# A change to a kernel

A Trainium2 kernel in raw Bass. Each change is traced through the code before it is run; then its result is given, and at the end why.

## The reference

~~~python
import numpy as np
import jax
import jax.numpy as jnp
def _softmax(x, axis=-1):
    return jax.nn.softmax(x, axis=axis)
def _gelu(x):
    return jax.nn.gelu(x, approximate=True)
def _silu(x):
    return jax.nn.silu(x)
def _sigmoid(x):
    return jax.nn.sigmoid(x)
def _layernorm(x, axis=-1, eps=1e-05):
    m = jnp.mean(x, axis=axis, keepdims=True)
    v = jnp.var(x, axis=axis, keepdims=True)
    return (x - m) / jnp.sqrt(v + eps)
def _scatter_add(tgt, idx, src, axis=0):
    return tgt.at[idx].add(src)
def _segment_sum(src, seg, n):
    return jax.ops.segment_sum(src, seg, n)
kernel_name = 'mk_flamingo_gated_d1_seqx_r2_9d30e7'
def setup_inputs(seed: int=0):
    np.random.seed(seed)
    _w = jnp.asarray
    def _rec_inputs():
        import jax
        import jax.numpy as jnp
        _rk = jax.random.key(seed)
        x = 0.5 + 0.2887 * jax.random.normal(jax.random.fold_in(_rk, 1), (4, 1024, 1024), jnp.float32)
        _lenS = 1024 - jax.random.randint(jax.random.fold_in(_rk, 7), (4,), 0, max(1, 1024 // 4) + 1, jnp.int32)
        _lenS2 = 1024 - jax.random.randint(jax.random.fold_in(_rk, 8), (4,), 0, max(1, 1024 // 4) + 1, jnp.int32)
        _ctx_512P = jax.random.normal(jax.random.fold_in(_rk, 11), (4, 16, 256), jnp.float32)
        _ctx_512c = jax.random.dirichlet(jax.random.fold_in(_rk, 511), 0.3 * jnp.ones((16,), jnp.float32), (4, 1024))
        _ctx_512t = jnp.einsum('bsk,bkd->bsd', _ctx_512c, _ctx_512P)
        _ctx_512t = _ctx_512t * jax.lax.rsqrt(jnp.mean(jnp.square(_ctx_512t)) + 1e-12) * 0.953939
        ctx_512 = 7.22013e-05 + 1.00017 * (_ctx_512t + 0.3 * jax.random.normal(jax.random.fold_in(_rk, 611), (4, 1024, 256), jnp.float32))
        _g = jax.random.normal(jax.random.fold_in(_rk, 9001), (2, 1), jnp.float32)
        _g = jnp.sign(_g) * jnp.maximum(jnp.abs(_g), 1.0) + (_g == 0) * 1.0
        g_xattn = _g[0]
        g_ffn = _g[1]
        return (x, ctx_512, g_xattn, g_ffn)
    x, ctx_512, g_xattn, g_ffn = _rec_inputs()
    def _L0_xattn_setup():
        import jax, jax.numpy as jnp
        import numpy as np
        P_ASEM = 0.6
        key = jax.random.key(seed)
        k1, k2, k3 = jax.random.split(key, 3)
        B, N, D = (8, 1024, 256)
        x = jax.random.normal(k1, (B, N, D), dtype=jnp.float32)
        adj = jax.random.uniform(k2, (B, N, N), dtype=jnp.float32)
        bound = 1.0 / np.sqrt(2 * D)
        W = jax.random.uniform(k3, (1, 2 * D), dtype=jnp.float32, minval=-bound, maxval=bound)
        b = jnp.zeros((1,), dtype=jnp.float32)
        return {'x': x, 'adj': adj, 'W': W, 'b': b}
    _L0_xattn_all = _L0_xattn_setup()
    _L0_xattn_in = {k: v for k, v in _L0_xattn_all.items() if k in ('W', 'b')}
    del _L0_xattn_all
    def _L0_ffn_setup():
        import jax, jax.numpy as jnp
        import numpy as np
        B, S, H, E = (4, 1024, 1024, 8)
        key = jax.random.key(seed)
        k_x, k_wg, k_w, k_b = jax.random.split(key, 4)
        x = jax.random.normal(k_x, (B, S, H), dtype=jnp.float32)
        wg = jax.random.normal(k_wg, (H, E), dtype=jnp.float32) * (1.0 / np.sqrt(H))
        W = jax.random.normal(k_w, (E, H, H), dtype=jnp.float32) * (1.0 / np.sqrt(H))
        b = jax.random.normal(k_b, (E, H), dtype=jnp.float32) * 0.01
        return {'x': x, 'wg': wg, 'W': W, 'b': b}
    _L0_ffn_all = _L0_ffn_setup()
    _L0_ffn_in = {k: v for k, v in _L0_ffn_all.items() if k in ('wg', 'W', 'b')}
    del _L0_ffn_all
    return {'x': x, 'ctx_512': ctx_512, 'g_xattn': g_xattn, 'g_ffn': g_ffn, 'L0_xattn_W': _L0_xattn_in['W'], 'L0_xattn_b': _L0_xattn_in['b'], 'L0_ffn_wg': _L0_ffn_in['wg'], 'L0_ffn_W': _L0_ffn_in['W'], 'L0_ffn_b': _L0_ffn_in['b']}
def reference(x, ctx_512, g_xattn, g_ffn, L0_xattn_W, L0_xattn_b, L0_ffn_wg, L0_ffn_W, L0_ffn_b):
    import jax
    import jax.numpy as jnp
    def _L0_xattn_ref(x, adj, W, b):
        import jax, jax.numpy as jnp
        import numpy as np
        P_ASEM = 0.6
        D = x.shape[-1]
        Wi = W[:, :D]
        Wj = W[:, D:]
        si = jnp.einsum('bnd,d->bn', x, Wi[0])
        sj = jnp.einsum('bnd,d->bn', x, Wj[0])
        xij = jax.nn.sigmoid(si[:, :, None] + sj[:, None, :] + b[0])
        return P_ASEM * xij + (1.0 - P_ASEM) * adj
    def _L0_ffn_ref(x, wg, W, b):
        import jax, jax.numpy as jnp
        import numpy as np
        B, S, H, E = (4, 1024, 1024, 8)
        Bv, Sv, Hv = x.shape
        Ev = W.shape[0]
        xt = x.reshape(-1, Hv)
        logits = xt @ wg
        probs = jax.nn.softmax(logits, axis=-1)
        idx = jnp.argmax(probs, axis=-1)
        gate = jnp.take_along_axis(probs, idx[:, None], axis=1)
        onehot = jax.nn.one_hot(idx, Ev, dtype=x.dtype)
        expert_out = jnp.einsum('nh,eoh->neo', xt, W) + b[None, :, :]
        combine = onehot * gate
        out = jnp.einsum('ne,neo->no', combine, expert_out)
        return out.reshape(Bv, Sv, Hv)
    x = x + jnp.tanh(g_xattn[0]) * _L0_xattn_ref(ctx_512, _layernorm(x, axis=-1), L0_xattn_W, L0_xattn_b)
    x = x + jnp.tanh(g_ffn[0]) * _L0_ffn_ref(_layernorm(x, axis=-1), L0_ffn_wg, L0_ffn_W, L0_ffn_b)
    return x
_drawn_inputs = setup_inputs
def setup_inputs(seed=0):
    import zlib
    import numpy as np
    out = dict(_drawn_inputs(seed))
    spreads = {}
    factors = {'L0_ffn_b': 8.0}
    for name, (base, spread) in spreads.items():
        noise = np.random.default_rng([zlib.crc32(name.encode()), seed]).standard_normal(out[name].shape)
        drawn = base * np.exp(spread * noise) if base else spread * noise
        out[name] = jnp.asarray(drawn.astype(out[name].dtype))
    for name, factor in factors.items():
        out[name] = (out[name] * factor).astype(out[name].dtype)
    return out
~~~

## The kernel

This version passes the check below. Parts that the changes do not touch are left out, as marked.

~~~python
from contextlib import ExitStack
import numpy as np
import concourse.bass as bass
from concourse import mybir
P = 128
F32 = mybir.dt.float32
F32R = mybir.dt.float32r
BF16 = mybir.dt.bfloat16
U32 = mybir.dt.uint32
I32 = mybir.dt.int32
ALU = mybir.AluOpType
ACT = mybir.ActivationFunctionType
AX = mybir.AxisListType
MIX = 0.6
EPS = 1e-5
def build(nc, x, ctx, g_xattn, g_ffn, mix_w, mix_b, wg, W, bias, out):
    B, S, H = x.shape
    D = ctx.shape[2]
    E = W.shape[0]
    N = B * S
    T = N // P
    K = H // P
    DC = D // P
    TB = S // P
    RING = 4
    assert (K, TB, DC) == (8, 8, 2) and T % RING == 0
    SLOTS = (N + E * (P - 1)) // P + 1
    assert SLOTS % RING == 0
    TAB = SLOTS + RING
    HALF = 512
    KH = K // 2
    G = 2 * K
    WP = 4
    NOBODY = 2 * N
    META = 4
    CG = 4
    NCG = T // CG
# ... lines 38 to 40 left out
    x1_rows = nc.dram_tensor("x1_rows", [N, H], F32, kind="Internal").ap()
    x1_t = x1_rows.rearrange("(b p c) h -> b c p h", b=B, c=TB)
    tok_rows = nc.dram_tensor("tok_rows", [N, META], F32, kind="Internal").ap()
    def tile_of(rows, t):
        return rows[bass.ds(t // TB, 1), bass.ds(t % TB, 1)].rearrange("b c p h -> (b c p) h")
    def group_of(rows, g):
        return rows[bass.ds(g // 2, 1), bass.ds(g % 2, 1)].rearrange("b a p h -> (b a p) h")
    w_blocks = W.rearrange("e (j p) h -> e j p h", p=P)
    st = ExitStack()
    with st:
        def sb(name, shape, dt=F32, where=st):
            return where.enter_context(nc.sbuf_tensor(name, shape, dt))
        def sem(name):
            return st.enter_context(nc.semaphore(name))
# ... lines 55 to 66 left out
            ctx_in = sb("ctx_in", [P, 2, CG * D], F32, zone1)
            ctx_tr = sb("ctx_tr", [P, CG, DC, P], F32, zone1)
            x1_tr = sb("x1_tr", [P, 2, K, P], F32, zone1)
# ... lines 70 to 77 left out
        with zone2:
# ... lines 79 to 81 left out
                x1 = sb("x1", [P, RING, H], F32, tiles_zone)
# ... lines 83 to 89 left out
            def sa(name, shape, dt=F32):
                return sb(name, shape, dt, zone2)
            ones = sa("ones", [P, P])
            ones_bf = sa("ones_bf", [P, P], BF16)
            rank_f = sa("rank_f", [P, P])
            rank_w = sa("rank_w", [P, P], BF16)
            wcol = sa("wcol", [P, 2 * DC])
            wj_bc = sa("wj_bc", [P, DC, P])
            gates = sa("gates", [P, 3])
            th = sa("th", [P, 2])
            c_sig = sa("c_sig", [P, 1])
            c_ln = sa("c_ln", [P, 1])
            half_b = sa("half_b", [P, 1])
            minus_half = sa("minus_half", [P, T])
            wg_sb = sa("wg_sb", [P, K, E])
            wg_mean = sa("wg_mean", [P, E])
            wg_c = sa("wg_c", [P, K, E])
            ln_raw = sa("ln_raw", [P, RING, 2, 6])
            ln_mv = sa("ln_mv", [P, RING, 2])
            ln_rs = sa("ln_rs", [P, RING, 4])
            ln_b = sa("ln_b", [P, RING])
            x1_raw = sa("x1_raw", [P, RING, 2, 6])
            si = sa("si", [P, T])
            lgt = sa("lgt", [E, 2, RING, P])
            mv_ring = sa("mv_ring", [P, RING, 2])
            x1_mv = sa("x1_mv", [P, T, 2])
            iota_lane = sa("iota_lane", [P, P])
            iota_slot = sa("iota_slot", [P, TAB])
            iota_full = sa("iota_full", [P, T])
# ... lines 119 to 145 left out
        bank = [st.enter_context(nc.psum_tensor(f"bank{i}", [P, HALF], F32)) for i in range(8)]
        out_ps = bank[0:2]
        xt_ps = bank[2:4]
        w_ps = bank[4:8]
        ctx_ps, sj_ps, lgt_ps, si_ps, mean_ps, lg_ps = bank[0:2], bank[4], bank[5], bank[6], bank[5], bank[7]
        rank_ps, total_ps = bank[0][:, 0:E * T], bank[0][:, E * T:2 * E * T]
        row_ps = bank[1]
        x_landed = [sem(f"x_landed{r}") for r in range(RING)]
        ctx_landed = [sem(f"ctx_landed{r}") for r in range(2)]
# ... lines 155 to 160 left out
        wcol_landed = sem("wcol_landed")
        wg_landed = sem("wg_landed")
# ... lines 163 to 169 left out
        tanh_ready = sem("tanh_ready")
        scales_ready = sem("scales_ready")
        wj_ready = sem("wj_ready")
        mean_ready = sem("mean_ready")
        wgc_ready = sem("wgc_ready")
        ctx_turned = sem("ctx_turned")
        ctx_copied = sem("ctx_copied")
        sj_summed = sem("sj_summed")
        sj_ready = sem("sj_ready")
        sig_ready = sem("sig_ready")
        raw_ready = sem("raw_ready")
        mv_ready = sem("mv_ready")
        lin_ready = sem("lin_ready")
        x1_ready = sem("x1_ready")
        raw1_ready = sem("raw1_ready")
        mv1_ready = sem("mv1_ready")
        mv_kept = sem("mv_kept")
        x1_turned = sem("x1_turned")
        x1_copied = sem("x1_copied")
        lgt_summed = sem("lgt_summed")
        lgt_copied = sem("lgt_copied")
        logits_ready = sem("logits_ready")
        iotas_ready = sem("iotas_ready")
        onehot_ready = sem("onehot_ready")
        less_max = sem("less_max")
        rstd_ready = sem("rstd_ready")
        scaled_ready = sem("scaled_ready")
        exp_ready = sem("exp_ready")
        gate_ready = sem("gate_ready")
# ... lines 199 to 216 left out
        LAST = T // RING - 1
        CTX_LOOPS = NCG - 2
        Q = T // 4
        W0_FIRST, W0_SECOND = 2, 4
        @block.sync
        def _(sp):
            for g in range(2):
                sp.dma_start(ctx_in[:, g, :], group_of(ctx_t, g)).then_inc(ctx_landed[g], 16)
            sp.dma_start(gates[:, 0:1], g_xattn.unsqueeze(0).to_broadcast([P, 1])).then_inc(gates_landed, 16)
            sp.dma_start(gates[:, 1:2], g_ffn.unsqueeze(0).to_broadcast([P, 1])).then_inc(gates_landed, 16)
            sp.dma_start(gates[:, 2:3], mix_b.unsqueeze(0).to_broadcast([P, 1])).then_inc(gates_landed, 16)
            with nc.allow_non_contiguous_dma(reason="512 weights, once, as columns"):
                sp.dma_start(wcol[:, :], mix_w.rearrange("a (c p) -> p (a c)", p=P)).then_inc(wcol_landed, 16)
            for r in range(RING):
                sp.dma_start(x_in[:, r, :], tile_of(x_t, r)).then_inc(x_landed[r], 16)
            sp.dma_start(wg_sb[:, :, :], wg.rearrange("(k p) e -> p k e", p=P)).then_inc(wg_landed, 16)
            sp.wait_ge(ctx_turned, 1)
            sp.dma_start(ctx_in[:, 0, :], group_of(ctx_t, 2)).then_inc(ctx_landed[0], 16)
            def tiles(i, ctx_par=None, more_x=True):
                for r in range(RING):
                    t = RING * i + r
                    sp.wait_ge(x1_ready, t + 1)
                    if more_x:
                        sp.dma_start(x_in[:, r, :], tile_of(x_t, t + RING)).then_inc(x_landed[r], 16)
                    sp.dma_start(tile_of(x1_t, t), x1[:, r, :]).then_inc(x1_stored[r], 16)
                    if r == 0 and ctx_par is not None:
                        sp.wait_ge(ctx_turned, i + 2)
                        sp.dma_start(ctx_in[:, ctx_par, :], group_of(ctx_t, i + 3)).then_inc(ctx_landed[ctx_par], 16)
                    if isinstance(i, int) and i >= LAST - 1:
                        j = RING * (i - LAST + 1) + r
                        sp.dma_start(w_raw[:, j, :], w_blocks[0, j]).then_inc(w_landed[j], 16)
            with sp.Fori(0, (NCG - 4) // 2) as ii:
                tiles(2 * ii, 1)
                tiles(2 * ii + 1, 0)
            tiles(NCG - 4, 1)
            for i in range(NCG - 3, LAST):
                tiles(i)
            tiles(LAST, more_x=False)
            sp.dma_start(bias_bc[:, 0, :], bias[0:1, :].to_broadcast([P, H])).then_inc(bias_landed, 16)
            sp.wait_ge(gate_ready, 1)
            sp.dma_start(tok_rows.rearrange("(b p c) m -> p b (c m)", b=B, c=TB),
                         tok[:, :, :].rearrange("p (b c) m -> p b (c m)", c=TB)).then_inc(tok_stored, 16)
            def load_weights(e):
                for j in range(K):
                    sp.wait_ge(w_turned, G * (e - 1) + 2 * j + 2)
                    sp.dma_start(w_raw[:, j, :], w_blocks[e, j]).then_inc(w_landed[j], 16)
            def load_bias(e):
                sp.wait_ge(w_lo_ready, G * e + 1)
                sp.dma_start(bias_bc[:, bass.ds(e % 2, 1), :].rearrange("p a h -> p (a h)"),
                             bias[bass.ds(e, 1), :].to_broadcast([P, H])).then_inc(bias_landed, 16)
            load_weights(1)
            with sp.Fori(1, E - 1) as e:
                load_bias(e)
                load_weights(e + 1)
            load_bias(E - 1)
        @block.gpsimd
        def _(pool):
            steps = [0]
            def link(ins):
                steps[0] += 1
                ins.then_inc(pool_step, 1)
                pool.wait_ge(pool_step, steps[0])
            nc.gpsimd.memset(minus_half[:, :], -0.5)
            link(nc.gpsimd.memset(ident[:, :], 0.0))
            link(nc.gpsimd.memset(ones[:, :], 1.0))
            link(nc.gpsimd.affine_select(out=ident[:, :], in_=ident[:, :], compare_op=ALU.not_equal, fill=1.0,
                                         base=0, pattern=[[-1, P]], channel_multiplier=1))
            nc.gpsimd.tensor_copy(ones_bf[:, :], ones[:, :])
            nc.gpsimd.memset(tok[:, :, :], 0.0)
            link(nc.gpsimd.affine_select(out=rank_f[:, :], in_=ones[:, :], compare_op=ALU.is_gt, fill=0.0,
                                         base=0, pattern=[[1, P]], channel_multiplier=-1))
            nc.gpsimd.tensor_scalar(rank_w[:, :], rank_f[:, :], -1.0, None, ALU.add).then_inc(masks_ready, 1)
            pool.wait_ge(scales_ready, 1)
            def settled(done, value):
                pool.wait_ge(done, value)
                pool.sem_inc(pool_passed, 1)
            def linear(t, r):
                first = steps[0] + 5 * t
                settled(mv_ready, t + 1)
                nc.gpsimd.tensor_scalar(ln_rs[:, r, 0:1], ln_mv[:, r, 1:2], EPS, None, ALU.add).then_inc(pool_step, 1)
                settled(pool_step, first + 1)
                nc.gpsimd.tensor_tensor(ln_rs[:, r, 1:2], ln_rs[:, r, 0:1], minus_half[:, 0:1],
                                        ALU.pow).then_inc(pool_step, 1)
                settled(pool_step, first + 2)
                nc.gpsimd.tensor_scalar(ln_rs[:, r, 2:3], ln_rs[:, r, 1:2], c_ln[:, 0:1], None,
                                        ALU.mult).then_inc(pool_step, 1)
                settled(pool_step, first + 3)
                nc.gpsimd.tensor_scalar(ln_rs[:, r, 3:4], ln_rs[:, r, 2:3], 1.0, None, ALU.add).then_inc(pool_step, 1)
                nc.gpsimd.tensor_scalar(ln_b[:, r:r + 1], ln_mv[:, r, 0:1], ln_rs[:, r, 2:3], -1.0,
                                        ALU.mult, ALU.mult).then_inc(pool_step, 1)
                settled(pool_step, first + 5)
                nc.gpsimd.tensor_scalar(x_in[:, r, :], x_in[:, r, :], ln_rs[:, r, 3:4], ln_b[:, r:r + 1],
                                        ALU.mult, ALU.add).then_inc(lin_ready, 1)
# ... lines 310 to 316 left out
                           allow_small_or_imprecise_dtypes=True)
            nc.gpsimd.iota(row[:, :].rearrange("p (b c) -> p b c", c=TB), [[S, B], [1, TB]], base=-NOBODY,
                           channel_multiplier=TB, allow_small_or_imprecise_dtypes=True).then_inc(iotas_ready, 1)
            with pool.Fori(0, T // RING) as i:
                for r in range(RING):
                    linear(RING * i + r, r)
            steps[0] += 5 * T
            pool.wait_ge(mv_kept, T // RING)
            link(nc.gpsimd.tensor_scalar(rstd[:, :], x1_mv[:, :, 1], EPS, None, ALU.add))
            link(nc.gpsimd.tensor_tensor(rstd[:, :], rstd[:, :], minus_half[:, :], ALU.pow))
            nc.gpsimd.tensor_copy(tok[:, :, 1], rstd[:, :])
            link(nc.gpsimd.tensor_tensor(tok[:, :, 2], x1_mv[:, :, 0], rstd[:, :], ALU.mult))
            nc.gpsimd.tensor_scalar(tok[:, :, 2], tok[:, :, 2], -1.0, None, ALU.mult).then_inc(rstd_ready, 1)
            pool.wait_ge(less_max, 1)
            nc.gpsimd.tensor_tensor(scaled[:, :, :], scaled[:, :, :], rstd[:, :].unsqueeze(1).to_broadcast([P, E, T]),
                                    ALU.mult).then_inc(scaled_ready, 1)
            pool.wait_ge(exp_ready, 1)
            nc.gpsimd.memset(meta_gat[:, :, :], 0.0)
            nc.gpsimd.memset(x_gat[:, :, :], 0.0)
# ... lines 336 to 358 left out
            AHEAD = RING - 1
# ... lines 360 to 375 left out
            for p in range(2):
                pool.wait_ge(row_stored[p], 16 * ((filled + 1 - p) // 2))
        @block.scalar
        def _(act):
            act.wait_ge(gates_landed, 48)
            nc.scalar.activation(th[:, :], gates[:, 0:2], ACT.Tanh).then_inc(tanh_ready, 1)
            def ctx_copy(g):
                act.wait_ge(ctx_turned, g + 1)
                for b in range(2):
                    last = nc.scalar.activation(
                        ctx_tr[:, 2 * b:2 * b + 2, :, :].rearrange("p c d n -> p (c d n)"), ctx_ps[b][:, :], ACT.Copy)
                last.then_inc(ctx_copied, 1)
            def sj_copy(g):
                act.wait_ge(sj_summed, g + 1)
                nc.scalar.activation(
                    sj[:, bass.ds((g // 2) % 2, 1), :, bass.ds(CG * (g % 2), CG)].rearrange("p a n c -> p c (a n)"),
                    sj_ps[:, :].rearrange("p (c n) -> p c n", c=CG), ACT.Identity, bias=half_b[:, 0:1])
                nc.scalar.activation(si[:, bass.ds(CG * g, CG)], si_ps[:, 0:CG], ACT.Identity,
                                     bias=half_b[:, 0:1]).then_inc(sj_ready, 1)
            def sigmoid(t, r):
                act.wait_ge(sj_ready, 2 * (t // TB) + 2)
                nc.scalar.activation(
                    sig[:, r % 2, :], sj[:, bass.ds((t // TB) % 2, 1), :, :].rearrange("p a n c -> p (a n c)"),
                    ACT.Sigmoid, bias=si[:, bass.ds(t, 1)]).then_inc(sig_ready, 1)
            act.wait_ge(scales_ready, 1)
            for g in range(2):
                ctx_copy(g)
                sj_copy(g)
            sigmoid(0, 0)
            def lgt_copy(i):
                act.wait_ge(lgt_summed, RING * i + RING)
                nc.scalar.activation(lgt[:, bass.ds(i % 2, 1), :, :].rearrange("e a t n -> e (a t n)"),
                                     lgt_ps[0:E, :], ACT.Copy).then_inc(lgt_copied, 1)
            def tiles(i, more_ctx, first=False, last=False):
                for r in range(RING):
                    t = RING * i + r
                    if more_ctx and r == 3:
                        sj_copy(i + 2)
                    if not (last and r == RING - 1):
                        act.wait_ge(x1_ready, t)
                        sigmoid(t + 1, (r + 1) % RING)
                    if r == 0 and not first:
                        lgt_copy(i - 1)
                    if more_ctx and r == 1:
                        ctx_copy(i + 2)
                    for g in range(2):
                        act.wait_ge(x1_turned, 2 * t + g + 1)
                        nc.scalar.activation(x1_tr[:, r % 2, KH * g:KH * (g + 1), :].rearrange("p k n -> p (k n)"),
                                             xt_ps[g][:, :], ACT.Copy).then_inc(x1_copied, 1)
            tiles(0, True, first=True)
            with act.Fori(1, CTX_LOOPS) as i:
# ... lines 427 to 484 left out
        def _(dve):
            steps = [0]
            def link(ins):
                steps[0] += 1
                ins.then_inc(dve_step, 1)
                dve.wait_ge(dve_step, steps[0])
            dve.wait_ge(tanh_ready, 1)
            nc.vector.tensor_scalar(c_sig[:, :], th[:, 0:1], MIX, None, ALU.mult)
            nc.vector.tensor_scalar(c_ln[:, :], th[:, 0:1], 1.0 - MIX, None, ALU.mult)
            nc.vector.tensor_scalar(half_b[:, :], gates[:, 2:3], 0.5, None, ALU.mult).then_inc(scales_ready, 1)
            dve.wait_ge(wcol_landed, 16)
            for c in range(DC):
                last = nc.vector.tensor_copy(wj_bc[:, c, :], wcol[:, DC + c:DC + c + 1].to_broadcast([P, P]))
            last.then_inc(wj_ready, 1)
            dve.wait_ge(mean_ready, 1)
            link(nc.vector.tensor_reduce(wg_mean[:, :], mean_ps[:, 0:K * E].rearrange("p (k e) -> p e k", k=K),
                                         AX.X, ALU.add))
            link(nc.vector.tensor_scalar(wg_mean[:, :], wg_mean[:, :], 1.0 / H, None, ALU.mult))
            nc.vector.tensor_tensor(wg_c[:, :, :], wg_sb[:, :, :],
                                    wg_mean[:, :].unsqueeze(1).to_broadcast([P, K, E]),
                                    ALU.subtract).then_inc(wgc_ready, 1)
            def settled(done, value):
                dve.wait_ge(done, value)
                dve.sem_inc(dve_passed, 1)
            def stats(t, r):
                dve.wait_ge(x_landed[r], 16 * ((t - r) // RING + 1))
                nc.vector.bn_stats(ln_raw[:, r, 0, :], x_in[:, r, 0:HALF])
                nc.vector.bn_stats(ln_raw[:, r, 1, :], x_in[:, r, HALF:H]).then_inc(raw_ready, 1)
            def moments(t, r):
                settled(raw_ready, t + 1)
                nc.vector.bn_aggr(ln_mv[:, r, :], ln_raw[:, r, :, :].rearrange("p a b -> p (a b)")).then_inc(mv_ready, 1)
            def tiles(i, last=False):
                for r in range(RING):
                    t = RING * i + r
                    ahead = not (last and r >= RING - 2)
                    dve.wait_ge(sig_ready, t + 1)
                    dve.wait_ge(lin_ready, t + 1)
                    dve.wait_ge(x1_stored[r], 16 * ((t - r) // RING))
                    nc.vector.scalar_tensor_tensor(out=x1[:, r, :], in0=sig[:, r % 2, :], scalar=c_sig[:, 0:1],
                                                   in1=x_in[:, r, :], op0=ALU.mult, op1=ALU.add).then_inc(x1_ready, 1)
                    if ahead:
                        stats(t + 2, (r + 2) % RING)
                    dve.wait_ge(x1_ready, t + 1)
                    nc.vector.bn_stats(x1_raw[:, r, 0, :], x1[:, r, 0:HALF])
                    nc.vector.bn_stats(x1_raw[:, r, 1, :], x1[:, r, HALF:H]).then_inc(raw1_ready, 1)
                    if ahead:
                        moments(t + 2, (r + 2) % RING)
                    settled(raw1_ready, t + 1)
                    nc.vector.bn_aggr(mv_ring[:, r, :],
                                      x1_raw[:, r, :, :].rearrange("p a b -> p (a b)")).then_inc(mv1_ready, 1)
                dve.wait_ge(mv1_ready, RING * i + RING)
                nc.vector.tensor_copy(x1_mv[:, bass.ds(RING * i, RING), :], mv_ring[:, :, :]).then_inc(mv_kept, 1)
            for t in range(2):
                stats(t, t)
                moments(t, t)
            with dve.Fori(0, LAST) as i:
                tiles(i)
            tiles(LAST, last=True)
            def cut_low(e, g, par):
                dve.wait_ge(w_hi_ready, G * e + g + 1)
                j, kh = g // 2, g % 2
                where = wt[:, bass.ds(par, 1), :, KH * kh:KH * (kh + 1), P * j:P * (j + 1)]
                nc.vector.tensor_tensor(where[:, :, 1].rearrange("p a k o -> p (a k) o"),
                                        w_ps[g % WP][:, :].rearrange("p (k o) -> p k o", k=KH),
                                        where[:, :, 0].rearrange("p a k o -> p (a k) o").bitcast(F32),
                                        ALU.subtract).then_inc(w_lo_ready, 1)
# ... lines 551 to 554 left out
            def after(step):
                dve.wait_ge(dve_step, step)
            def by_token(ap):
                return ap.rearrange("p e t -> p t e")
# ... lines 559 to 596 left out
            link(nc.vector.tensor_scalar(slot[:, :], pos[:, :], 7, None, ALU.arith_shift_right))
            nc.vector.tensor_scalar(lane[:, :], pos[:, :], P - 1, None, ALU.bitwise_and).then_inc(slots_ready, 1)
            dve.wait_ge(exp_ready, 1)
            link(nc.vector.reduce_sum(esum[:, :], by_token(scaled[:, :, :]), AX.X))
            link(nc.vector.reciprocal(esum[:, :], esum[:, :]))
            dve.wait_ge(rstd_ready, 1)
            nc.vector.tensor_scalar(tok[:, :, 0], esum[:, :], th[:, 1:2], None, ALU.mult).then_inc(gate_ready, 1)
            link(nc.vector.tensor_tensor(slot_hot[:, :, :], iota_slot[:, :].unsqueeze(1).to_broadcast([P, T, TAB]),
                                         slot[:, :].unsqueeze(2).to_broadcast([P, T, TAB]), ALU.is_equal))
# ... lines 606 to 682 left out
                        dve.nop()
        @block.tensor
        def _(pe):
            pe.wait_ge(masks_ready, 1)
            pe.wait_ge(wg_landed, 16)
            nc.tensor.matmul(mean_ps[:, 0:K * E], ones[:, :], wg_sb[:, :, :].rearrange("p k e -> p (k e)"),
                             start=True, stop=True).then_inc(mean_ready, 1)
            pe.wait_ge(wj_ready, 1)
            def turn_context(g, par):
                pe.wait_ge(ctx_landed[par], 16 * ((g - par) // 2 + 1))
                for c in range(CG):
                    for d in range(DC):
                        last = nc.tensor.transpose(ctx_ps[c // 2][:, P * (2 * (c % 2) + d):P * (2 * (c % 2) + d + 1)],
                                                   ctx_in[:, par, D * c + P * d:D * c + P * (d + 1)], ident[:, :])
                last.then_inc(ctx_turned, 1)
            def sum_sj(g):
                pe.wait_ge(ctx_copied, g + 1)
                for d in range(DC):
                    nc.tensor.matmul(sj_ps[:, :].rearrange("p (c n) -> p c n", c=CG), wj_bc[:, d, :],
                                     ctx_tr[:, :, d, :], start=(d == 0), stop=(d == DC - 1))
            def sum_si(g):
                for c in range(CG):
                    for d in range(DC):
                        last = nc.tensor.matmul(si_ps[:, c:c + 1], ctx_tr[:, c, d, :], wcol[:, d:d + 1],
                                                start=(d == 0), stop=(d == DC - 1))
                last.then_inc(sj_summed, 1)
            for g in range(2):
                turn_context(g, g)
                pe.wait_ge(sj_ready, g)
                sum_sj(g)
                sum_si(g)
            pe.wait_ge(wgc_ready, 1)
            def router_by_token(i, par):
                pe.wait_ge(lgt_copied, i + 1)
                for r in range(RING):
                    last = nc.tensor.matmul(
                        lg_ps[:, 0:E * T].rearrange("p (e t) -> p e t", e=E)[:, :, bass.ds(RING * i + r, 1)]
                        .rearrange("p e a -> p (e a)"),
                        lgt[:, par, r, :], ident[0:E, 0:E], start=True, stop=True)
                last.then_inc(logits_ready, 1)
            def tiles(i, par, more_ctx=True, first=False):
                for r in range(RING):
                    t = RING * i + r
                    pe.wait_ge(x1_ready, t + 1)
                    for g in range(2):
                        for k in range(KH):
                            last = nc.tensor.transpose(xt_ps[g][:, P * k:P * (k + 1)],
                                                       x1[:, r, P * (KH * g + k):P * (KH * g + k + 1)], ident[:, :])
                        last.then_inc(x1_turned, 1)
                    if more_ctx:
                        if r == 0:
                            turn_context(i + 2, par)
                        if r == 1:
                            pe.wait_ge(sj_ready, i + 2)
                            sum_sj(i + 2)
                        if r == 2:
                            sum_si(i + 2)
                    if r == 3 and not first:
                        router_by_token(i - 1, 1 - par)
                    if r == 0 and not first:
                        pe.wait_ge(lgt_copied, i)
                    pe.wait_ge(x1_copied, 2 * t + 2)
                    for k in range(K):
                        last = nc.tensor.matmul(lgt_ps[0:E, P * r:P * (r + 1)], wg_c[:, k, :], x1_tr[:, r % 2, k, :],
                                                start=(k == 0), stop=(k == K - 1))
                    last.then_inc(lgt_summed, 1)
            tiles(0, 0, first=True)
            tiles(1, 1)
            with pe.Fori(1, CTX_LOOPS // 2) as ii:
                tiles(2 * ii, 0)
                tiles(2 * ii + 1, 1)
            for i in range(CTX_LOOPS, LAST + 1):
                tiles(i, i % 2, more_ctx=False)
            router_by_token(LAST, LAST % 2)
            def weight_group(e, g):
                j, kh = g // 2, g % 2
                if kh == 0:
                    pe.wait_ge(w_landed[j], 16 * e + 16)
                for k in range(KH):
                    c = KH * kh + k
                    last = nc.tensor.transpose(w_ps[g % WP][:, P * k:P * (k + 1)], w_raw[:, j, P * c:P * (c + 1)],
                                               ident[:, :])
                last.then_inc(w_turned, 1)
# ... lines 766 to 830 left out
def kernel(**inputs):
# ... lines 832 to 836 left out
    for name in names:
        a = np.ascontiguousarray(inputs[name])
        arrays[f"in_{name}"] = a
        args.append(nc.dram_tensor(f"in_{name}", a.shape, mybir.dt.from_np(a.dtype), kind="ExternalInput").ap())
    shape = inputs["x"].shape
    args.append(nc.dram_tensor("out_x", shape, F32, kind="ExternalOutput").ap())
# ... lines 843 to 846 left out
~~~

## The check

Each version is built for the chip and then run in the instruction-level simulator with its race detector on. The run must end, and the outputs must be finite and agree with the reference within bounds. A version can fail by a data race, a semaphore race, a deadlock, NaN or inf, wrong values, a read of memory that it has not written, or a refusal by the build. The simulator fills memory that was never written with NaN and refuses most reads of bytes that still belong to an earlier tile. The race detector takes semaphore waits and drains, with what follows from them, as order. Queue order serves between TensorE's matmuls and transposes, except in the row-tile case below; on another engine it does not order a compute instruction's write after an earlier compute instruction's read, whatever the distance. It also counts as data races, when nothing orders them, two engines on one PSUM bank and 32-partition quadrant, reads included; two matmuls from different row tiles of one tiling mode into one bank and quadrant; and two Pool instructions in which different Q7 cores both read or both write the same 16 partitions, the cores being counted from each operand's start partition. A wait on an engine's compute instruction covers its earlier compute instructions. Most reads of SBUF or PSUM bytes last written under another tensor's name are refused, padding included.

## Change 1, to the kernel above

~~~diff
--- before.py
+++ after.py
@@ -93,13 +93,16 @@
             ones_bf = sa("ones_bf", [P, P], BF16)
             rank_f = sa("rank_f", [P, P])
             rank_w = sa("rank_w", [P, P], BF16)
-            wcol = sa("wcol", [P, 2 * DC])
+            wcol = sa("wcol", [P, DC])
+            wi_bc = sa("wi_bc", [P, D])
             wj_bc = sa("wj_bc", [P, DC, P])
             gates = sa("gates", [P, 3])
             th = sa("th", [P, 2])
             c_sig = sa("c_sig", [P, 1])
             c_ln = sa("c_ln", [P, 1])
-            half_b = sa("half_b", [P, 1])
+            c_mean = sa("c_mean", [P, 1])
+            unused = sa("unused", [P, 2, H], BF16)
+            eps_sum = sa("eps_sum", [P, RING])
             minus_half = sa("minus_half", [P, T])
             wg_sb = sa("wg_sb", [P, K, E])
             wg_mean = sa("wg_mean", [P, E])
@@ -108,11 +111,11 @@
             ln_mv = sa("ln_mv", [P, RING, 2])
             ln_rs = sa("ln_rs", [P, RING, 4])
             ln_b = sa("ln_b", [P, RING])
-            x1_raw = sa("x1_raw", [P, RING, 2, 6])
+            sig_sum = sa("sig_sum", [P, T])
+            x1_neg = sa("x1_neg", [P, T])
+            x1_sq = sa("x1_sq", [P, T])
             si = sa("si", [P, T])
             lgt = sa("lgt", [E, 2, RING, P])
-            mv_ring = sa("mv_ring", [P, RING, 2])
-            x1_mv = sa("x1_mv", [P, T, 2])
             iota_lane = sa("iota_lane", [P, P])
             iota_slot = sa("iota_slot", [P, TAB])
             iota_full = sa("iota_full", [P, T])
@@ -147,7 +150,7 @@
         out_ps = bank[0:2]
         xt_ps = bank[2:4]
         w_ps = bank[4:8]
-        ctx_ps, sj_ps, lgt_ps, si_ps, mean_ps, lg_ps = bank[0:2], bank[4], bank[5], bank[6], bank[5], bank[7]
+        ctx_ps, sj_ps, lgt_ps, mean_ps, lg_ps = bank[0:2], bank[4], bank[5], bank[6], bank[7]
         rank_ps, total_ps = bank[0][:, 0:E * T], bank[0][:, E * T:2 * E * T]
         row_ps = bank[1]
         x_landed = [sem(f"x_landed{r}") for r in range(RING)]
@@ -170,6 +173,8 @@
         tanh_ready = sem("tanh_ready")
         scales_ready = sem("scales_ready")
         wj_ready = sem("wj_ready")
+        wi_landed = sem("wi_landed")
+        ones_ready = sem("ones_ready")
         mean_ready = sem("mean_ready")
         wgc_ready = sem("wgc_ready")
         ctx_turned = sem("ctx_turned")
@@ -181,9 +186,9 @@
         mv_ready = sem("mv_ready")
         lin_ready = sem("lin_ready")
         x1_ready = sem("x1_ready")
-        raw1_ready = sem("raw1_ready")
-        mv1_ready = sem("mv1_ready")
-        mv_kept = sem("mv_kept")
+        neg_ready = sem("neg_ready")
+        sq_ready = sem("sq_ready")
+        si_ready = sem("si_ready")
         x1_turned = sem("x1_turned")
         x1_copied = sem("x1_copied")
         lgt_summed = sem("lgt_summed")
@@ -192,6 +197,8 @@
         iotas_ready = sem("iotas_ready")
         onehot_ready = sem("onehot_ready")
         less_max = sem("less_max")
+        var_ready = sem("var_ready")
+        std_kept = sem("std_kept")
         rstd_ready = sem("rstd_ready")
         scaled_ready = sem("scaled_ready")
         exp_ready = sem("exp_ready")
@@ -226,11 +233,14 @@
             sp.dma_start(gates[:, 1:2], g_ffn.unsqueeze(0).to_broadcast([P, 1])).then_inc(gates_landed, 16)
             sp.dma_start(gates[:, 2:3], mix_b.unsqueeze(0).to_broadcast([P, 1])).then_inc(gates_landed, 16)
             with nc.allow_non_contiguous_dma(reason="512 weights, once, as columns"):
-                sp.dma_start(wcol[:, :], mix_w.rearrange("a (c p) -> p (a c)", p=P)).then_inc(wcol_landed, 16)
+                sp.dma_start(wcol[:, :], mix_w[:, D:2 * D].rearrange("a (c p) -> p (a c)", p=P)).then_inc(wcol_landed, 16)
+            sp.dma_start(wi_bc[:, :], mix_w[:, 0:D].to_broadcast([P, D])).then_inc(wi_landed, 16)
             for r in range(RING):
                 sp.dma_start(x_in[:, r, :], tile_of(x_t, r)).then_inc(x_landed[r], 16)
-            sp.dma_start(wg_sb[:, :, :], wg.rearrange("(k p) e -> p k e", p=P)).then_inc(wg_landed, 16)
+                if r == 0:
+                    sp.dma_start(wg_sb[:, :, :], wg.rearrange("(k p) e -> p k e", p=P)).then_inc(wg_landed, 16)
             sp.wait_ge(ctx_turned, 1)
+            sp.wait_ge(si_ready, CG)
             sp.dma_start(ctx_in[:, 0, :], group_of(ctx_t, 2)).then_inc(ctx_landed[0], 16)
             def tiles(i, ctx_par=None, more_x=True):
                 for r in range(RING):
@@ -277,8 +287,10 @@
                 ins.then_inc(pool_step, 1)
                 pool.wait_ge(pool_step, steps[0])
             nc.gpsimd.memset(minus_half[:, :], -0.5)
+            nc.gpsimd.memset(eps_sum[:, :], H * EPS)
             link(nc.gpsimd.memset(ident[:, :], 0.0))
             link(nc.gpsimd.memset(ones[:, :], 1.0))
+            pool.sem_inc(ones_ready, 1)
             link(nc.gpsimd.affine_select(out=ident[:, :], in_=ident[:, :], compare_op=ALU.not_equal, fill=1.0,
                                          base=0, pattern=[[-1, P]], channel_multiplier=1))
             nc.gpsimd.tensor_copy(ones_bf[:, :], ones[:, :])
@@ -317,16 +329,25 @@
                            allow_small_or_imprecise_dtypes=True)
             nc.gpsimd.iota(row[:, :].rearrange("p (b c) -> p b c", c=TB), [[S, B], [1, TB]], base=-NOBODY,
                            channel_multiplier=TB, allow_small_or_imprecise_dtypes=True).then_inc(iotas_ready, 1)
-            with pool.Fori(0, T // RING) as i:
+            def x1_std(i):
+                four = bass.ds(RING * i, RING)
+                settled(sq_ready, RING * i + RING)
+                nc.gpsimd.tensor_tensor(rstd[:, four], x1_sq[:, four], eps_sum[:, :], ALU.add).then_inc(var_ready, 1)
+                settled(var_ready, i + 1)
+                nc.gpsimd.tensor_tensor(rstd[:, four], rstd[:, four], minus_half[:, 0:RING], ALU.pow).then_inc(
+                    rstd_ready, 1)
+            for r in range(RING):
+                linear(r, r)
+            with pool.Fori(1, T // RING) as i:
                 for r in range(RING):
                     linear(RING * i + r, r)
+                x1_std(i - 1)
+            x1_std(LAST)
             steps[0] += 5 * T
-            pool.wait_ge(mv_kept, T // RING)
-            link(nc.gpsimd.tensor_scalar(rstd[:, :], x1_mv[:, :, 1], EPS, None, ALU.add))
-            link(nc.gpsimd.tensor_tensor(rstd[:, :], rstd[:, :], minus_half[:, :], ALU.pow))
+            pool.wait_ge(rstd_ready, T // RING)
+            link(nc.gpsimd.tensor_scalar(rstd[:, :], rstd[:, :], float(np.sqrt(H)), None, ALU.mult))
             nc.gpsimd.tensor_copy(tok[:, :, 1], rstd[:, :])
-            link(nc.gpsimd.tensor_tensor(tok[:, :, 2], x1_mv[:, :, 0], rstd[:, :], ALU.mult))
-            nc.gpsimd.tensor_scalar(tok[:, :, 2], tok[:, :, 2], -1.0, None, ALU.mult).then_inc(rstd_ready, 1)
+            nc.gpsimd.tensor_tensor(tok[:, :, 2], x1_neg[:, :], rstd[:, :], ALU.mult).then_inc(std_kept, 1)
             pool.wait_ge(less_max, 1)
             nc.gpsimd.tensor_tensor(scaled[:, :, :], scaled[:, :, :], rstd[:, :].unsqueeze(1).to_broadcast([P, E, T]),
                                     ALU.mult).then_inc(scaled_ready, 1)
@@ -379,6 +400,7 @@
         def _(act):
             act.wait_ge(gates_landed, 48)
             nc.scalar.activation(th[:, :], gates[:, 0:2], ACT.Tanh).then_inc(tanh_ready, 1)
+            nc.scalar.activation(unused[:, 1, 0:2], gates[:, 0:2], ACT.Sigmoid)
             def ctx_copy(g):
                 act.wait_ge(ctx_turned, g + 1)
                 for b in range(2):
@@ -389,14 +411,13 @@
                 act.wait_ge(sj_summed, g + 1)
                 nc.scalar.activation(
                     sj[:, bass.ds((g // 2) % 2, 1), :, bass.ds(CG * (g % 2), CG)].rearrange("p a n c -> p c (a n)"),
-                    sj_ps[:, :].rearrange("p (c n) -> p c n", c=CG), ACT.Identity, bias=half_b[:, 0:1])
-                nc.scalar.activation(si[:, bass.ds(CG * g, CG)], si_ps[:, 0:CG], ACT.Identity,
-                                     bias=half_b[:, 0:1]).then_inc(sj_ready, 1)
+                    sj_ps[:, :].rearrange("p (c n) -> p c n", c=CG), ACT.Identity, bias=gates[:, 2:3]).then_inc(sj_ready, 1)
             def sigmoid(t, r):
                 act.wait_ge(sj_ready, 2 * (t // TB) + 2)
+                act.wait_ge(si_ready, t + 1)
                 nc.scalar.activation(
                     sig[:, r % 2, :], sj[:, bass.ds((t // TB) % 2, 1), :, :].rearrange("p a n c -> p (a n c)"),
-                    ACT.Sigmoid, bias=si[:, bass.ds(t, 1)]).then_inc(sig_ready, 1)
+                    ACT.Sigmoid, bias=si[:, bass.ds(t, 1)], accum_out=sig_sum[:, bass.ds(t, 1)]).then_inc(sig_ready, 1)
             act.wait_ge(scales_ready, 1)
             for g in range(2):
                 ctx_copy(g)
@@ -414,10 +435,15 @@
                     if not (last and r == RING - 1):
                         act.wait_ge(x1_ready, t)
                         sigmoid(t + 1, (r + 1) % RING)
-                    if r == 0 and not first:
+                    if r == 1 and not first:
                         lgt_copy(i - 1)
                     if more_ctx and r == 1:
                         ctx_copy(i + 2)
+                    act.wait_ge(neg_ready, t + 1)
+                    if not (first and r == 0):
+                        act.wait_ge(sq_ready, t)
+                    nc.scalar.activation(unused[:, 1, :], x1[:, r, :], ACT.Square, bias=x1_neg[:, bass.ds(t, 1)],
+                                         accum_out=x1_sq[:, bass.ds(t, 1)]).then_inc(sq_ready, 1)
                     for g in range(2):
                         act.wait_ge(x1_turned, 2 * t + g + 1)
                         nc.scalar.activation(x1_tr[:, r % 2, KH * g:KH * (g + 1), :].rearrange("p k n -> p (k n)"),
@@ -491,11 +517,24 @@
             dve.wait_ge(tanh_ready, 1)
             nc.vector.tensor_scalar(c_sig[:, :], th[:, 0:1], MIX, None, ALU.mult)
             nc.vector.tensor_scalar(c_ln[:, :], th[:, 0:1], 1.0 - MIX, None, ALU.mult)
-            nc.vector.tensor_scalar(half_b[:, :], gates[:, 2:3], 0.5, None, ALU.mult).then_inc(scales_ready, 1)
+            nc.vector.tensor_scalar(c_mean[:, :], th[:, 0:1], -MIX / H, None, ALU.mult).then_inc(scales_ready, 1)
             dve.wait_ge(wcol_landed, 16)
             for c in range(DC):
-                last = nc.vector.tensor_copy(wj_bc[:, c, :], wcol[:, DC + c:DC + c + 1].to_broadcast([P, P]))
+                last = nc.vector.tensor_copy(wj_bc[:, c, :], wcol[:, c:c + 1].to_broadcast([P, P]))
             last.then_inc(wj_ready, 1)
+            def sum_si(g, c, par):
+                t = CG * g + c
+                if not (isinstance(t, int) and t == 0):
+                    dve.wait_ge(si_ready, t)
+                nc.vector.scalar_tensor_tensor(
+                    out=unused[:, 0, 0:D], in0=ctx_in[:, par, D * c:D * (c + 1)],
+                    scalar=1.0, in1=wi_bc[:, :], op0=ALU.mult, op1=ALU.mult,
+                    accum_out=si[:, bass.ds(t, 1)]).then_inc(si_ready, 1)
+            dve.wait_ge(wi_landed, 16)
+            for g in range(2):
+                dve.wait_ge(ctx_landed[g], 16)
+                for c in range(CG):
+                    sum_si(g, c, g)
             dve.wait_ge(mean_ready, 1)
             link(nc.vector.tensor_reduce(wg_mean[:, :], mean_ps[:, 0:K * E].rearrange("p (k e) -> p e k", k=K),
                                          AX.X, ALU.add))
@@ -513,7 +552,7 @@
             def moments(t, r):
                 settled(raw_ready, t + 1)
                 nc.vector.bn_aggr(ln_mv[:, r, :], ln_raw[:, r, :, :].rearrange("p a b -> p (a b)")).then_inc(mv_ready, 1)
-            def tiles(i, last=False):
+            def tiles(i, ctx_par=None, last=False):
                 for r in range(RING):
                     t = RING * i + r
                     ahead = not (last and r >= RING - 2)
@@ -522,22 +561,25 @@
                     dve.wait_ge(x1_stored[r], 16 * ((t - r) // RING))
                     nc.vector.scalar_tensor_tensor(out=x1[:, r, :], in0=sig[:, r % 2, :], scalar=c_sig[:, 0:1],
                                                    in1=x_in[:, r, :], op0=ALU.mult, op1=ALU.add).then_inc(x1_ready, 1)
+                    nc.vector.tensor_scalar(x1_neg[:, bass.ds(t, 1)], sig_sum[:, bass.ds(t, 1)], c_mean[:, 0:1],
+                                            ln_mv[:, r, 0:1], ALU.mult, ALU.subtract).then_inc(neg_ready, 1)
                     if ahead:
                         stats(t + 2, (r + 2) % RING)
-                    dve.wait_ge(x1_ready, t + 1)
-                    nc.vector.bn_stats(x1_raw[:, r, 0, :], x1[:, r, 0:HALF])
-                    nc.vector.bn_stats(x1_raw[:, r, 1, :], x1[:, r, HALF:H]).then_inc(raw1_ready, 1)
+                    if ctx_par is not None:
+                        if r == 0:
+                            dve.wait_ge(ctx_landed[ctx_par], 16 * ((i + 2 - ctx_par) // 2 + 1))
+                        sum_si(i + 2, r, ctx_par)
+                    elif ahead:
+                        dve.wait_ge(raw_ready, t + 3)
                     if ahead:
                         moments(t + 2, (r + 2) % RING)
-                    settled(raw1_ready, t + 1)
-                    nc.vector.bn_aggr(mv_ring[:, r, :],
-                                      x1_raw[:, r, :, :].rearrange("p a b -> p (a b)")).then_inc(mv1_ready, 1)
-                dve.wait_ge(mv1_ready, RING * i + RING)
-                nc.vector.tensor_copy(x1_mv[:, bass.ds(RING * i, RING), :], mv_ring[:, :, :]).then_inc(mv_kept, 1)
             for t in range(2):
                 stats(t, t)
                 moments(t, t)
-            with dve.Fori(0, LAST) as i:
+            with dve.Fori(0, CTX_LOOPS // 2) as ii:
+                tiles(2 * ii, 0)
+                tiles(2 * ii + 1, 1)
+            for i in range(CTX_LOOPS, LAST):
                 tiles(i)
             tiles(LAST, last=True)
             def cut_low(e, g, par):
@@ -599,7 +641,7 @@
             dve.wait_ge(exp_ready, 1)
             link(nc.vector.reduce_sum(esum[:, :], by_token(scaled[:, :, :]), AX.X))
             link(nc.vector.reciprocal(esum[:, :], esum[:, :]))
-            dve.wait_ge(rstd_ready, 1)
+            dve.wait_ge(std_kept, 1)
             nc.vector.tensor_scalar(tok[:, :, 0], esum[:, :], th[:, 1:2], None, ALU.mult).then_inc(gate_ready, 1)
             link(nc.vector.tensor_tensor(slot_hot[:, :, :], iota_slot[:, :].unsqueeze(1).to_broadcast([P, T, TAB]),
                                          slot[:, :].unsqueeze(2).to_broadcast([P, T, TAB]), ALU.is_equal))
@@ -683,35 +725,32 @@
                         dve.nop()
         @block.tensor
         def _(pe):
+            pe.wait_ge(ones_ready, 1)
+            for n in range(8):
+                nc.tensor.matmul(mean_ps[:, 0:P], ones[:, :], ones[:, :], start=True, stop=True)
             pe.wait_ge(masks_ready, 1)
-            pe.wait_ge(wg_landed, 16)
-            nc.tensor.matmul(mean_ps[:, 0:K * E], ones[:, :], wg_sb[:, :, :].rearrange("p k e -> p (k e)"),
-                             start=True, stop=True).then_inc(mean_ready, 1)
-            pe.wait_ge(wj_ready, 1)
-            def turn_context(g, par):
+            def turn_context(g, par, banks=ctx_ps):
                 pe.wait_ge(ctx_landed[par], 16 * ((g - par) // 2 + 1))
                 for c in range(CG):
                     for d in range(DC):
-                        last = nc.tensor.transpose(ctx_ps[c // 2][:, P * (2 * (c % 2) + d):P * (2 * (c % 2) + d + 1)],
+                        last = nc.tensor.transpose(banks[c // 2][:, P * (2 * (c % 2) + d):P * (2 * (c % 2) + d + 1)],
                                                    ctx_in[:, par, D * c + P * d:D * c + P * (d + 1)], ident[:, :])
                 last.then_inc(ctx_turned, 1)
             def sum_sj(g):
                 pe.wait_ge(ctx_copied, g + 1)
                 for d in range(DC):
-                    nc.tensor.matmul(sj_ps[:, :].rearrange("p (c n) -> p c n", c=CG), wj_bc[:, d, :],
-                                     ctx_tr[:, :, d, :], start=(d == 0), stop=(d == DC - 1))
-            def sum_si(g):
-                for c in range(CG):
-                    for d in range(DC):
-                        last = nc.tensor.matmul(si_ps[:, c:c + 1], ctx_tr[:, c, d, :], wcol[:, d:d + 1],
-                                                start=(d == 0), stop=(d == DC - 1))
+                    last = nc.tensor.matmul(sj_ps[:, :].rearrange("p (c n) -> p c n", c=CG), wj_bc[:, d, :],
+                                            ctx_tr[:, :, d, :], start=(d == 0), stop=(d == DC - 1))
                 last.then_inc(sj_summed, 1)
-            for g in range(2):
-                turn_context(g, g)
-                pe.wait_ge(sj_ready, g)
-                sum_sj(g)
-                sum_si(g)
-            pe.wait_ge(wgc_ready, 1)
+            turn_context(0, 0)
+            turn_context(1, 1, xt_ps)
+            pe.wait_ge(wj_ready, 1)
+            sum_sj(0)
+            pe.wait_ge(sj_ready, 1)
+            sum_sj(1)
+            pe.wait_ge(wg_landed, 16)
+            nc.tensor.matmul(mean_ps[:, 0:K * E], ones[:, :], wg_sb[:, :, :].rearrange("p k e -> p (k e)"),
+                             start=True, stop=True).then_inc(mean_ready, 1)
             def router_by_token(i, par):
                 pe.wait_ge(lgt_copied, i + 1)
                 for r in range(RING):
@@ -720,32 +759,36 @@
                         .rearrange("p e a -> p (e a)"),
                         lgt[:, par, r, :], ident[0:E, 0:E], start=True, stop=True)
                 last.then_inc(logits_ready, 1)
+            def logits(i, r, t):
+                pe.wait_ge(x1_copied, 2 * t + 2)
+                for k in range(K):
+                    last = nc.tensor.matmul(lgt_ps[0:E, P * r:P * (r + 1)], wg_c[:, k, :], x1_tr[:, r % 2, k, :],
+                                            start=(k == 0), stop=(k == K - 1))
+                last.then_inc(lgt_summed, 1)
             def tiles(i, par, more_ctx=True, first=False):
                 for r in range(RING):
                     t = RING * i + r
                     pe.wait_ge(x1_ready, t + 1)
+                    if not (first and r == 0):
+                        pe.wait_ge(x1_copied, 2 * t)
                     for g in range(2):
                         for k in range(KH):
                             last = nc.tensor.transpose(xt_ps[g][:, P * k:P * (k + 1)],
                                                        x1[:, r, P * (KH * g + k):P * (KH * g + k + 1)], ident[:, :])
                         last.then_inc(x1_turned, 1)
-                    if more_ctx:
-                        if r == 0:
-                            turn_context(i + 2, par)
-                        if r == 1:
-                            pe.wait_ge(sj_ready, i + 2)
-                            sum_sj(i + 2)
-                        if r == 2:
-                            sum_si(i + 2)
+                    if r == 1 and not first:
+                        pe.wait_ge(lgt_copied, i)
+                    if first and r == 0:
+                        pe.wait_ge(wgc_ready, 1)
+                    else:
+                        logits(i if r else i - 1, (r - 1) % RING, t - 1)
+                    if more_ctx and r == 0:
+                        turn_context(i + 2, par)
+                    if more_ctx and r == 2:
+                        pe.wait_ge(sj_ready, i + 2)
+                        sum_sj(i + 2)
                     if r == 3 and not first:
                         router_by_token(i - 1, 1 - par)
-                    if r == 0 and not first:
-                        pe.wait_ge(lgt_copied, i)
-                    pe.wait_ge(x1_copied, 2 * t + 2)
-                    for k in range(K):
-                        last = nc.tensor.matmul(lgt_ps[0:E, P * r:P * (r + 1)], wg_c[:, k, :], x1_tr[:, r % 2, k, :],
-                                                start=(k == 0), stop=(k == K - 1))
-                    last.then_inc(lgt_summed, 1)
             tiles(0, 0, first=True)
             tiles(1, 1)
             with pe.Fori(1, CTX_LOOPS // 2) as ii:
@@ -753,6 +796,7 @@
                 tiles(2 * ii + 1, 1)
             for i in range(CTX_LOOPS, LAST + 1):
                 tiles(i, i % 2, more_ctx=False)
+            logits(LAST, RING - 1, T - 1)
             router_by_token(LAST, LAST % 2)
             def weight_group(e, g):
                 j, kh = g // 2, g % 2
~~~

### Trace

1. The hunks, in order.
   - Buffers: `wcol` halves; `wi_bc`, `c_mean`, `unused`, `eps_sum`, `sig_sum`, `x1_neg` and `x1_sq` arrive; `half_b`, `x1_raw`, `mv_ring` and `x1_mv` go.
   - PSUM: `mean_ps` moves to bank 6 and `si_ps` goes.
   - Semaphores: `wi_landed`, `ones_ready`, `neg_ready`, `sq_ready`, `si_ready`, `var_ready` and `std_kept` arrive; three go.
   - sync: `wcol` and `wi_bc` loads, `wg_sb` after the first x tile, a `si_ready` wait.
   - Pool: `eps_sum`, `ones_ready`, `x1_std` per four tiles, a new tail.
   - Scalar: a warm-up Sigmoid, `b` as the `sj` bias, a sigmoid sum, a Square with a sum, `lgt_copy` at r == 1.
   - Vector: `sum_si`, `x1_neg`; the x1 `bn_stats` go.
   - TensorE: warm-up matmuls, `turn_context` with `banks`, group 1 into `xt_ps`, logits one tile late.

2. Sizes: N = 4096, T = 32, NCG = 8, CTX_LOOPS = 6, LAST = 7. Net growth is about 5 KiB per partition, mostly `unused` (4096 bytes) and `wi_bc` (1024). The allocation total cannot be formed, since many `sb` lines are left out.

3. Start of TensorE. `ones_ready` rises after `link(nc.gpsimd.memset(ones...` has waited for that memset, so the warm-up reads written bytes. Eight matmuls and then the mean matmul write bank 6 with `start=True`. The vector engine reads bank 6 only after `mean_ready`, and `sum_sj` uses bank 4. This closes.

4. Does each transposed context group have a reader? TensorE now issues `turn_context(0, 0)` into banks 0 and 1, then `turn_context(1, 1, xt_ps)` into banks 2 and 3. The reader is `ctx_copy(g)`. Its body lies between two scalar hunks: the first ends at old line 384, the next begins at old 389, and their offset is 22 on both sides of the gap, so those lines are untouched. They read `ctx_ps[b][:, :]`, banks 0 and 1, for every g.

5. By hand: `ctx_copy(0)` waits for `ctx_turned` 1 and copies group 0. `sj_copy(0)` waits for `sj_summed` 1. `ctx_copy(1)` waits for `ctx_turned` 2 and again copies banks 0 and 1. Has anything refilled them? The next writer is `turn_context(2, 0)` inside `tiles(0)`, after `pe.wait_ge(x1_ready, t + 1)`, and x1 tile 0 needs `sig_ready` 1, which the scalar queue gives after `ctx_copy(1)`. So banks 0 and 1 still hold group 0. Banks 2 and 3 are overwritten by tile 0's x1 transposes with no reader.

6. Consequence: `sum_sj(1)` yields group 0's sums, and `sj_copy(1)` puts them at c = 4..7 of `sj` for batch 0. Half of the 1024 features of batch 0's sigmoid use the wrong context rows. The values are finite and written, so neither NaN nor an unwritten read follows. The sum over D = 256 has spread about 0.4; the sigmoid moves by roughly 0.1, times 0.6 and `tanh(g)` of at least 0.76 in size. That moves x1 by several hundredths for batch 0's tokens, then passes through the layernorm and the router, where some choices may flip.

7. Might a race be met first? PSUM on this path: `ctx_copy(1)` reads banks 0 and 1 while TensorE may be writing banks 2 and 3, which are different banks. `ctx_tr` is rewritten by `ctx_copy(1)` only after `sj_copy(0)` waited for `sum_sj(0)`. Closed.

8. Context reload. `ctx_in[:, 0, :]` is reloaded after `ctx_turned` 1 and `si_ready` 4. Later loads of group i + 3 follow `x1_ready` 4i + 1, which stands behind `sum_si(i + 1, ...)` on the vector queue, so that wait covers the read.

9. `sum_si`: each call waits for `si_ready` t before reusing `unused[:, 0, 0:D]`, and `sigmoid` waits for `si_ready` t + 1. Groups 0 and 1 come first, then i + 2 for i = 0..5, making 32 columns. `scalar_tensor_tensor` takes two SBUF inputs starting in the same quadrant, the safe case by the Trainium skill's VectorE page.

10. x1 statistics. `x1_neg` is `sig_sum * (-MIX * th / H) - mean(x)`, the negative mean of x1, because the linear part keeps the mean of x. Square with that bias sums the squared deviations; `H * EPS` is added, the power is taken, then `sqrt(H)` multiplies: correct. Square reads `x1` after `neg_ready`. x1 slot r is rewritten at t + 4 after `sig_ready` t + 5, from a scalar instruction queued behind Square(t). `unused[:, 1, :]` is held by `sq_ready` t; the warm-up write before the first Square is covered by the self-wait on `sj_ready`.

11. `ln_mv[:, r, 0:1]`, read at tile t, is rewritten by `moments(t + 4)` during tile t + 2. There `settled(raw_ready, t + 5)` waits on a vector instruction queued after that read. Closed. Pool reads `x1_neg` only after `sq_ready`, which follows `neg_ready`.

12. TensorE pipelining. Transposes into `xt_ps` wait for `x1_copied` 2t. `x1_tr` half r % 2 is refilled for t + 2 after `x1_turned`, behind logits(t). At tile 4i, logits(4i - 1) brings `lgt_summed` to 4i; the scalar engine copies at r == 1; TensorE waits for `lgt_copied` i before logits(4i). In the middle trip i = 2, `turn_context(4)` at r = 0 feeds `ctx_copy(4)` at r = 1, `sum_sj(4)` at r = 2 and `sj_copy(4)` at r = 3: no cycle. At the end, `logits(LAST, 3, 31)` brings `lgt_summed` to 32. The final scalar `lgt_copy` is left out and is not guessed at.

13. Pool: `x1_std(i - 1)` needs `sq_ready` 4i, which depends only on earlier linear tiles, so it can proceed. `std_kept` replaces `rstd_ready` before the vector engine's `tok` write. Closed.

14. The forecast rests on the bank mismatch of steps 4 to 6. It is certain on every schedule, ordered, finite and silent until outputs are compared. No race or cycle shows in the printed lines. The remaining doubt is whether the tolerance would absorb an error in batch 0 alone, which its size makes unlikely. Wrong values are expected.

Verdict before the run: it gives wrong values (chance of passing: 4 in 100).

### Result

The version gave wrong values.

~~~text
output 0 (4, 1024, 1024): relative error 4.823e-02 (under 2e-2 is asked for); farthest at (0, 817, 420): 1.037619948387146 for 3.0514349937438965
~~~

## Trying a fix

Steps 4 to 6 found this fault. The message's farthest element lies in batch 0, and feature 420 is 8 * 52 + 4, in the c = 4..7 half. A repair can make the reader of group 1 take `xt_ps`, which keeps the early `turn_context(1, 1, xt_ps)`.

~~~diff
--- before.py
+++ after.py
@@ -402,9 +402,9 @@
             nc.scalar.activation(th[:, :], gates[:, 0:2], ACT.Tanh).then_inc(tanh_ready, 1)
             nc.scalar.activation(unused[:, 1, 0:2], gates[:, 0:2], ACT.Sigmoid)
-            def ctx_copy(g):
+            def ctx_copy(g, banks=ctx_ps):
                 act.wait_ge(ctx_turned, g + 1)
                 for b in range(2):
                     last = nc.scalar.activation(
-                        ctx_tr[:, 2 * b:2 * b + 2, :, :].rearrange("p c d n -> p (c d n)"), ctx_ps[b][:, :], ACT.Copy)
+                        ctx_tr[:, 2 * b:2 * b + 2, :, :].rearrange("p c d n -> p (c d n)"), banks[b][:, :], ACT.Copy)
                 last.then_inc(ctx_copied, 1)
             def sj_copy(g):
@@ -421,5 +421,5 @@
             act.wait_ge(scales_ready, 1)
             for g in range(2):
-                ctx_copy(g)
+                ctx_copy(g, xt_ps if g else ctx_ps)
                 sj_copy(g)
             sigmoid(0, 0)
~~~

`ctx_copy(1)` now reads banks 2 and 3 after `ctx_turned` 2, so `sj` gets group 1. Later groups keep banks 0 and 1. The new read could race with the x1 transposes of tile 0, but `sum_sj(1)` waits for `ctx_copied` 2 before them on TensorE. No count or space changes. A smaller numerical error hidden by this one remains possible, though the statistics check out by hand. Chance of passing: 93 in 100.

The patched version passed the check.

The pass confirms that group 1's sums now come from group 1, and that no fault hidden by this one remains within the check's bounds. The patch cures the fault and adds no wait. Nothing of the change is given up: group 1 is still transposed into `xt_ps` before group 0's copy is awaited. No other printed copy needs mending. The patched version was not run on a chip.

## Why change 1 failed

The rule comes from the code: a copy must read the banks that its own producer filled, and a semaphore count does not say which banks those are. In the earlier kernel `turn_context(g, g)` always wrote `ctx_ps`, and `sum_sj(0)` waited for `ctx_copied` 1 before group 1 was transposed. A chip would compute the same wrong sums, because the addresses are in the instructions.

The trace in hindsight. The forecast was right. Step 4 decided it, by using the hunk offsets to show that the body of `ctx_copy` is unchanged. One clause of step 7 is false: while `ctx_copy(1)` reads banks 0 and 1, TensorE cannot be writing banks 2 and 3. That copy waits for `ctx_turned` 2, which ends those transposes, and the next writes there wait for `x1_ready` 1. An overlap with those transposes is possible only with `ctx_copy(0)`. The step's finding of no race stands. In the patched version `ctx_copy(1)` does read banks 2 and 3, and the same order protects it.

The recount agrees: growth is 5032 bytes per partition by the printed shapes, `sum_si` fills 8 + 24 = 32 columns, and `lgt_summed` ends at 32. The result settles step 14's doubt about the tolerance. The final `lgt_copy` was left out, and step 12 did not guess at it; the patched version leaves it as it was and passes.

To carry over. When a change sends one call of a producer to other PSUM banks, find the consumer of that same call and check which banks it reads, even if its lines stand outside the diff. Semaphore counts can all match while the copy takes older, validly written data.
